# A change to a kernel

A Trainium2 kernel in raw Bass for eight cores. Each change is traced through the code before it is run; then its result is given, and at the end why.

## The inputs

From the reference program:

~~~python
kernel_name = 'mk_sandwich_d1_jaxref_1024_491c61'
def setup_inputs(seed: int = 0):
    np.random.seed(seed)
    _w = jnp.asarray
    def _L0_attn_setup():
        import jax, jax.numpy as jnp
        import numpy as np
        HEADS = 8
        K_SIZE = 64
        key = jax.random.key(seed)
        k1, k2, k3, k4 = jax.random.split(key, 4)
        B, C, D = (4, 2048, 1024)
        return {'x': jax.random.normal(k1, (B, C, D), dtype=jnp.float32), 'Mq': jax.random.normal(k2, (D, HEADS * K_SIZE), dtype=jnp.float32) * 0.02, 'Mk': jax.random.normal(k3, (D, HEADS * K_SIZE), dtype=jnp.float32) * 0.02, 'Mv': jax.random.normal(k4, (D, 1024), dtype=jnp.float32) * 0.02}
    _L0_attn_in = _L0_attn_setup()
    def _L0_ffn_setup():
        import jax, jax.numpy as jnp
        import numpy as np
        DIM = 1024
        HIDDEN = 3072
        SCALE = 1.0 / 127.0
        def _dequant(w_int, dtype):
            return w_int.astype(dtype) * jnp.asarray(SCALE, dtype)
        key = jax.random.key(seed)
        k_x, k_g, k_u, k_d = jax.random.split(key, 4)
        x = jax.random.normal(k_x, (4, 2048, DIM), dtype=jnp.float32)
        w_gate = jax.random.randint(k_g, (HIDDEN, DIM), -127, 128, dtype=jnp.int32)
        w_up = jax.random.randint(k_u, (HIDDEN, DIM), -127, 128, dtype=jnp.int32)
        w_down = jax.random.randint(k_d, (DIM, HIDDEN), -127, 128, dtype=jnp.int32)
        return {'x': x, 'w_gate': w_gate, 'w_up': w_up, 'w_down': w_down}
    _L0_ffn_in = _L0_ffn_setup()
    _d = {
        "L0_attn_x": _L0_attn_in["x"],
        "L0_attn_Mq": _L0_attn_in["Mq"],
        "L0_attn_Mk": _L0_attn_in["Mk"],
        "L0_attn_Mv": _L0_attn_in["Mv"],
        "L0_ffn_w_gate": _L0_ffn_in["w_gate"],
        "L0_ffn_w_up": _L0_ffn_in["w_up"],
        "L0_ffn_w_down": _L0_ffn_in["w_down"],
    }
    _x0 = _d["L0_attn_x"]
    _d["L0_attn_x"] = jax.random.normal(jax.random.fold_in(jax.random.key(seed), 1), (16, 2048, 1024), dtype=_x0.dtype)
    del _x0
    return _d
~~~

## The kernel

This version passes the check below. Parts that the changes do not touch are left out, as marked.

~~~python
import numpy as np
from collections import namedtuple
from contextlib import ExitStack
import concourse.bass as bass
import concourse.mybir as mybir
from concourse.bass_utils import run_bass_kernel_spmd
from concourse.alu_op_type import AluOpType
F32 = mybir.dt.float32
BF16 = mybir.dt.bfloat16
I32 = mybir.dt.int32
AF = mybir.ActivationFunctionType
AL = AluOpType
NB = 2
D = 1024
HID = 3072
NHT = 24
NBLK = 8
NKT = 256
ROW = 1088
EPS = 1e-5
EPS4 = 1e-5 * (254.0 * 127.0 * 127.0) ** 2
LEAD = 42
WD_EARLY = 10
SLOTS_PER_BLK = 32
Slot = namedtuple("Slot", "kind T blk which i g j c bank before eng count")
def slot_order():
    def tp(T):
        return ("tp", T, T // 4, None, None, None, None, None)
    def qk(blk, which, i):
        return ("qk", None, blk, which, i, None, None, None)
    def qkn(blk, which, i, g):
        return ("qkn", None, blk, which, i, g, None, None)
    def val(blk, j, c):
        return ("v", None, blk, None, None, None, j, c)
    ahead = [tp(T) for T in range(4)]
    ahead += [qk(0, w, i) for w in range(2) for i in range(4)]
    ahead += [tp(4), tp(5)]
    halves = [[qkn(1, w, i, g) for w in range(2) for i in range(4)] for g in range(2)]
    ahead += halves[0][:6] + [tp(6)] + halves[0][6:7] + [tp(7)] + halves[0][7:] + halves[1]
    n = 0
    for blk in range(2):
        for c in range(2):
            for j in range(4):
                if n in (8, 10, 12, 14):
                    ahead.append(tp(4 + n // 2))
                ahead.append(val(blk, j, c))
                n += 1
    for blk in (2, 3):
        keys = [qk(blk, w, i) for w in range(2) for i in range(4)]
        vals = [val(blk, j, c) for j in range(4) for c in range(2)]
        for u, unit in enumerate(keys + vals if blk == 2 else vals + keys):
            if u % 4 == 2:
                ahead.append(tp(4 * (blk + 1) + u // 4))
            ahead.append(unit)
    units = []
    for part in ((4, 5), (6,), (7,)):
        units += [qk(blk, w, i) for blk in part for w in range(2) for i in range(4)]
        units += [val(blk, j, c) for blk in part for j in range(4) for c in range(2)]
    turn_at = {u: 20 + i for i, u in enumerate((1, 3, 5, 6, 25, 27, 29, 30, 33, 37, 41, 45))}
    steps, at = [], 0
    turned2 = 0
    for K in range(LEAD):
        upto = 64 * (K + 1) // LEAD
        step = []
        for u in range(at, upto):
            step.append(units[u])
            if u in turn_at:
                step.append(tp(turn_at[u]))
        if turned2 < 4 and K == (30, 32, 39, 40)[turned2]:
            step.insert(1, ("tp2", turned2, None, None, None, None, None, None))
# ... lines 71 to 74 left out
def slot_table():
    ahead, steps = slot_order()
    table, last, count = [], {}, {"dve": 0, "act": 0}
    def add(what, bank, eng):
        count[eng] += 1
        table.append(Slot(*what, bank, last.get(bank), eng, count[eng]))
        last[bank] = len(table) - 1
    n = k = 0
    for what in ahead:
        if what[0] == "tp":
            add(what, 4 + k % 4, "dve")
            k += 1
# ... lines 87 to 91 left out
    for step in steps:
        first = len(table)
        turns = any(what[0] in ("tp", "tp2") for what in step)
        for k, what in enumerate(step):
            two = not turns and len(step) > 1
            eng = "dve" if what[0] in ("tp", "tp2") or two and k == 0 else "act"
            add(what, 2 + n % 2, eng)
            n += 1
        of_step.append(range(first, len(table)))
    return table, len(ahead), of_step, [last[b] for b in (0, 1)], [last[b] for b in range(4, 8)]
SLOTS, NAHEAD, STEP_SLOTS, LAST_O, LAST_S = slot_table()
NSLOT = len(SLOTS)
TP_AT = {s.T: p for p, s in enumerate(SLOTS) if s.kind == "tp"}
TP2_AT = {s.T: p for p, s in enumerate(SLOTS) if s.kind == "tp2"}
FIRST_V = {s.blk: p for p, s in reversed(list(enumerate(SLOTS))) if s.kind == "v"}
LAST_UNIT = {s.blk: p for p, s in enumerate(SLOTS) if s.kind not in ("tp", "tp2")}
DIRECT = (8, 22)
def v_loads(K, c):
    return sum(k >= DIRECT[c] for k in range(K % 6, K + 1, 6))
def qk_slots(blk, which):
    return [p for p, s in enumerate(SLOTS) if s.blk == blk and s.which == which]
def v_slots(pair, half):
    return [p for p, s in enumerate(SLOTS) if s.kind == "v" and s.blk // 2 == pair and s.j % 2 == half]
STATS_AT, NORM_AT = {}, {}
for _T in range(32):
# ... lines 117 to 121 left out
    else:
        _s, _n = TP_AT[_T] - 5, TP_AT[_T] - 2
    STATS_AT.setdefault(_s, []).append(_T)
    NORM_AT.setdefault(_n, []).append(_T)
LN_EVEN = {18: [("stat", 0, 0)], 19: [("stat", 0, 1)], 20: [("stat", 1, 0), ("var", None, 0)],
           21: [("stat", 1, 1), ("var", None, 1)], 22: [("res", None, 0)], 23: [("res", None, 1)],
           24: [("st3", None, 0)], 25: [("st3", None, 1), ("out", None, 0)], 26: [("out", None, 1)]}
LN_ODD = {18: [("stat", 0, 0), ("stat", 0, 1)],
# ... lines 130 to 132 left out
TURN_EVEN, TURN_ODD = {26: 0, 27: 1}, {23: 0, 24: 1}
SCALE_EVEN, SCALE_ODD = {21: (0,), 22: (1,)}, {20: (0, 1)}
def group_of(K):
    G = (K - 18) // 16
    return (G, K - 16 * G) if 0 <= G < 16 else (None, None)
def ln_steps(K):
    G, off = group_of(K)
    return [] if G is None else [(G, *step) for step in (LN_EVEN, LN_ODD)[G % 2].get(off, [])]
def ln_scales(K):
    G, off = group_of(K)
    return [] if G is None else [(G, d) for d in (SCALE_EVEN, SCALE_ODD)[G % 2].get(off, ())]
def turn_of(K):
    G, off = group_of(K)
    d = None if G is None else (TURN_EVEN, TURN_ODD)[G % 2].get(off)
    return None if d is None or G < 2 else 2 * G + d
def av_of(K):
    if not 4 <= K < NKT + 4:
        return []
    lo = 4 * (K // 4 - 1) + 2 * (K % 2)
    return [(lo, K % 4 // 2), (lo + 1, K % 4 // 2)]
def av_count(K, c):
    return 8 * (K // 4) + 4 * c + K % 4 + 1
def unload_of(K):
    if K < 6 or K > NKT + 4 or K % 2:
        return None
    return (K // 4 - 1, 0) if K % 4 == 2 else (K // 4 - 2, 1)
def build():
    nc = bass.Bass("TRN2", target_bir_lowering=False, dynamic_dma_scratch_size=16384)
    x_hbm = nc.dram_tensor("x", [NB, 2048, D], F32, kind="ExternalInput").ap()
    mq_hbm = nc.dram_tensor("mq", [D, 512], F32, kind="ExternalInput").ap()
    mk_hbm = nc.dram_tensor("mk", [D, 512], F32, kind="ExternalInput").ap()
    mv_hbm = nc.dram_tensor("mv", [D, D], F32, kind="ExternalInput").ap()
    gu_hbm = nc.dram_tensor("gu", [NHT, 128, 2048], I32, kind="ExternalInput").ap()
    wd_hbm = nc.dram_tensor("wd", [NHT, 128, 1024], I32, kind="ExternalInput").ap()
    out_hbm = nc.dram_tensor("out", [NB, 2048, D], F32, kind="ExternalOutput").ap()
    gu_bf = nc.dram_tensor("gu_bf", [NHT, 128, 2, ROW], BF16, kind="Internal").ap()
    qk_d = nc.dram_tensor("qk_d", [16, 128, 2048], BF16, kind="Internal").ap()
    v_d = nc.dram_tensor("v_d", [2 * NB, 2, 128, 4096], BF16, kind="Internal").ap()
    es = ExitStack()
    def sb(name, shape, dt, scope=es):
        return scope.enter_context(nc.sbuf_tensor(name, shape, dt))
    def pt(name, shape, dt):
        return es.enter_context(nc.psum_tensor(name, shape, dt))
    def sem(name):
        return es.enter_context(nc.semaphore(name))
    q_xl = [sem(f"q_xl{i}") for i in range(4)]
    q_w = [sem(f"q_w{i}") for i in range(6)]
    q_qks = [sem(f"q_qks{i}") for i in range(NBLK)]
    q_vs = [sem(f"q_vs{i}") for i in range(4)]
    q_qk = [sem(f"q_qk{i}") for i in range(2)]
    q_v = [sem(f"q_v{i}") for i in range(12)]
    q_x1 = [sem(f"q_x1{i}") for i in range(8)]
    q_conv = [sem(f"q_conv{i}") for i in range(NHT)]
    q_wgu = [sem(f"q_wgu{i}") for i in range(4)]
    q_wd = sem("q_wd")
    q_out = [sem(f"q_out{i}") for i in range(8)]
    pe_slot, pe_s, pe_av = sem("pe_slot"), sem("pe_s"), sem("pe_av")
    pe_gate, pe_up, pe_dn, pe_x2 = sem("pe_gate"), sem("pe_up"), sem("pe_dn"), sem("pe_x2")
    act_xn, act_ev, act_exp, act_tanh = sem("act_xn"), sem("act_ev"), sem("act_exp"), sem("act_tanh")
    act_sc2, act_half, act_sc4 = sem("act_sc2"), sem("act_half"), sem("act_sc4")
    dve_const, dve_chain = sem("dve_const"), sem("dve_chain")
    dve_varA, dve_varB, dve_varC = sem("dve_varA"), sem("dve_varB"), sem("dve_varC")
    dve_ev, dve_rs, dve_vs = sem("dve_ev"), sem("dve_rs"), [sem("dve_vs0"), sem("dve_vs1")]
    dve_unl, dve_res2, dve_x2, dve_x2T = sem("dve_unl"), sem("dve_res2"), sem("dve_x2"), sem("dve_x2T")
    dve_stt, dve_h, dve_half, dve_res4 = sem("dve_stt"), sem("dve_h"), sem("dve_half"), sem("dve_res4")
    pool_io, pool_rs = sem("pool_io"), sem("pool_rs")
    pool_A, pool_B, pool_C = sem("pool_A"), sem("pool_B"), sem("pool_C")
    ev_sem = {"dve": dve_ev, "act": act_ev}
    mhalf = sb("mhalf", [128, 2], F32)
    ident = sb("ident", [128, 128], BF16)
    warm = sb("warm", [128, 1], F32)
    bnB = sb("bnB", [128, 96], F32)
    mvB = sb("mvB", [128, 16], F32)
    vfB = sb("vfB", [128, 8], F32)
    rsB = sb("rsB", [128, 8], F32)
    nbB = sb("nbB", [128, 8], F32)
    bnC = sb("bnC", [128, 24], F32)
    mvC = sb("mvC", [128, 4], F32)
    vfC = sb("vfC", [128, 2], F32)
    rsC = sb("rsC", [128, 2], F32)
    nbC = sb("nbC", [128, 2], F32)
    accx = sb("accx", [128, 16], F32)
    rsx = sb("rsx", [128, 16], F32)
    E = sb("E", [128, 10 * 1024], BF16)
    vt = [sb(f"vt{i}", [128, 512], BF16) for i in range(12)]
    qk = sb("qk", [128, 2 * 3072], BF16)
    x1 = [sb(f"x1_{i}", [128, 1024], F32) for i in range(4)]
    y2 = [sb(f"y2_{i}", [128, 1024], F32) for i in range(3)]
    x2 = [sb(f"x2_{i}", [128, 1024], BF16) for i in range(2)]
    x2T = [sb("x2T0", [128, 8 * 512], BF16)]
    ramp = ExitStack()
    io_p = sb("io_p", [128, 128], F32, ramp)
    io_c = sb("io_c", [128, 128], F32, ramp)
    bnA = sb("bnA", [128, 48], F32, ramp)
    mvA = sb("mvA", [128, 8], F32, ramp)
    vfA = sb("vfA", [128, 4], F32, ramp)
    rsA = sb("rsA", [128, 4], F32, ramp)
    nbA = sb("nbA", [128, 4], F32, ramp)
    xl = [sb(f"xl{i}", [128, 1024], F32, ramp) for i in range(4)]
    xn = [sb(f"xn{i}", [128, 1024], BF16, ramp) for i in range(4)]
    wq = sb("wq", [128, 8 * 512], BF16, ramp)
    wk = sb("wk", [128, 8 * 512], BF16, ramp)
    wv = sb("wv", [128, 8 * 1024], BF16, ramp)
    xnT = [sb(f"xnT{i}", [128, 8 * 512], BF16, ramp) for i in range(2)]
    vst = [sb(f"vst{i}", [128, 4096], BF16, ramp) for i in range(4)]
    qst = [sb(f"qst{i}", [128, 2048], BF16, ramp) for i in range(2)]
    kst = [sb(f"kst{i}", [128, 2048], BF16, ramp) for i in range(2)]
    ramp.close()
    th = sb("th", [128, 512], F32)
    wgu = [sb(f"wgu{i}", [128, 2048], BF16) for i in range(4)]
    wd = sb("wd_sb", [128, NHT * 1024], BF16)
    hT = sb("hT", [128, NHT * 512], BF16)
    y4 = [sb(f"y4_{i}", [128, 1024], F32) for i in range(2)]
    x1 += [sb(f"x1_{i}", [128, 1024], F32) for i in range(4, 8)]
    x2T += [sb("x2T1", [128, 8 * 512], BF16)]
    with ExitStack() as early:
        turned = [early.enter_context(nc.psum_tensor(f"tp{i}", [128, 1024], BF16)) for i in range(8)]
    O = [pt(f"O{i}", [128, 512], F32) for i in range(2)]
    F = [pt(f"F{i}", [128, 512], F32) for i in range(2)]
    S = pt("S", [128, 2048], F32)
    BANKS = O + F
    def gate_bank(n, ht):
        return O[0] if n == NBLK - 1 and ht % 2 else F[0]
    def xnT_part(T):
        return bass.AP(xnT[T // 4 % 2], 128 * (T % 4), [[4096, 128], [512, 8], [1, 128]])
    def x2T_part(n):
        return bass.AP(x2T[n // 4 % 2], 128 * (n % 4), [[4096, 128], [512, 8], [1, 128]])
    def x_tile(T):
        return x1[T] if T < 4 else xl[T % 4]
    def v_slot(K, c):
        return 6 * c + K % 6
    def y2_half(G, c, d):
        return y2[(2 * G + c) % 3][:, 512 * d:512 * (d + 1)]
    def copied_to(s):
        if s.kind == "tp":
            return xnT_part(s.T), turned[s.bank][:, :]
        if s.kind == "tp2":
            return x2T_part(s.T), turned[s.bank][:, :]
        if s.kind == "v":
            st = vst[2 * (s.blk // 2 % 2) + s.j % 2]
            return (bass.AP(st, 2048 * s.c + 256 * (s.blk % 2) + 128 * (s.j // 2),
                            [[4096, 128], [512, 4], [1, 128]]), BANKS[s.bank][:, :])
        if s.blk == 0:
            return (bass.AP(qk, 1024 * s.which + 256 * s.i, [[6144, 128], [3072, 2], [1, 256]]),
                    BANKS[s.bank][:, :])
        st = (qst, kst)[s.which][s.blk % 2]
        if s.kind == "qkn":
            lo = 1024 * s.g + 256 * s.i
            return st[:, lo:lo + 256], BANKS[s.bank][:, 0:256]
        return bass.AP(st, 256 * s.i, [[2048, 128], [1024, 2], [1, 256]]), BANKS[s.bank][:, :]
    def wait_copied(eng, slots):
        for who in ("dve", "act"):
            n = max([SLOTS[p].count for p in slots if SLOTS[p].eng == who], default=0)
            if n:
                eng.wait_ge(ev_sem[who], n)
    def wait_staging(eng, s):
        if s.kind in ("qk", "qkn") and s.blk >= 3:
            eng.wait_ge(q_qks[s.blk - 2], 32)
        if s.kind == "v" and s.blk >= 4:
            eng.wait_ge(dve_vs[s.blk // 2 % 2], DIRECT[s.blk // 2 % 2])
            eng.wait_ge(q_vs[2 * (s.blk // 2 % 2) + s.j % 2], 16)
    def wait_ramp(eng):
        eng.wait_ge(pe_slot, NSLOT)
        for blk in (6, 7):
            eng.wait_ge(q_qks[blk], 32)
        for i in range(4):
            eng.wait_ge(q_vs[i], 32)
    def ffn_of(s):
        return s // SLOTS_PER_BLK, s % SLOTS_PER_BLK
    with nc.Block("main") as block:
        @block.tensor
        def _(t):
            t.wait_ge(dve_const, 3)
            def slot_ready(p):
                s = SLOTS[p]
                if s.before is not None:
                    wait_copied(t, [s.before])
                if s.kind == "tp":
                    t.wait_ge(act_xn, s.T + 1)
                elif s.kind == "tp2":
                    t.wait_ge(dve_x2, s.T + 1)
                elif s.kind == "qkn":
                    wait_copied(t, [TP_AT[4 * s.blk + 2 * s.g + j] for j in range(2)])
                elif s.kind == "qk":
                    wait_copied(t, [TP_AT[4 * s.blk + j] for j in range(4)])
                else:
                    wait_copied(t, [TP_AT[4 * s.blk + s.j]])
                    t.wait_ge(q_w[4 + s.c], 16)
            def turn(bank, tile):
                for dt in range(8):
                    mm = t.transpose(bank[:, 128 * dt:128 * (dt + 1)], tile[:, 128 * dt:128 * (dt + 1)],
                                     ident[:, :])
                return mm
            def turn_x2(n, u, m):
                t.wait_ge(dve_x2, n + 1)
                if u <= NHT:
                    t.wait_ge(dve_h, NHT * (m // 8) + u)
                elif u % 2 == 0:
                    t.wait_ge(dve_half, m // 2)
                else:
                    t.wait_ge(act_half, m // 2 + 1)
                turn(turned[2 if u > NHT and u % 2 else 3], x2[n % 2]).then_inc(pe_x2, 1)
            def slot(p):
                s = SLOTS[p]
                slot_ready(p)
                if s.kind == "tp2":
                    return turn(turned[s.bank], x2[s.T % 2]).then_inc(pe_slot, 1)
                if s.kind == "tp":
                    return turn(turned[s.bank], xn[s.T % 4]).then_inc(pe_slot, 1)
                bank = BANKS[s.bank]
                for dt in range(8):
                    if s.kind == "v":
                        lo = 512 * dt + 128 * s.j
                        mm = t.matmul(bank[:, :], xnT[s.blk % 2][:, lo:lo + 128],
                                      wv[:, 1024 * dt + 512 * s.c:1024 * dt + 512 * (s.c + 1)],
                                      start=dt == 0, stop=dt == 7)
                    else:
                        w, lo = (wq, wk)[s.which], 512 * dt + 128 * s.i
                        at, n = (512 * dt, 512) if s.kind == "qk" else (512 * dt + 256 * s.g, 256)
                        mm = t.matmul(bank[:, 0:n], w[:, lo:lo + 128], xnT[s.blk % 2][:, at:at + n],
                                      start=dt == 0, stop=dt == 7)
                mm.then_inc(pe_slot, 1)
            def block0(which, rows, half):
                w, p = (wq, wk)[which], 4 + 4 * which
                at, n = (0, 512) if half is None else (256 * half, 256)
                for dt in rows:
                    if dt % 4 == 0:
                        t.wait_ge(q_w[2 * which + dt // 4], 16)
                    for i in range(4):
                        if dt == 0:
                            wait_copied(t, [s for s in (SLOTS[p + i].before,) if s is not None])
                        mm = t.matmul(BANKS[SLOTS[p + i].bank][:, at:at + n],
                                      w[:, 512 * dt + 128 * i:512 * dt + 128 * (i + 1)],
                                      xnT[0][:, 512 * dt + at:512 * dt + at + n],
                                      start=dt == 0 and not half, stop=dt == 7 and half != 0)
                        if dt == 7 and half != 0:
                            mm.then_inc(pe_slot, 1)
            def warm_up(n):
                for _ in range(n):
                    t.matmul(S[:, 1536:2048], ident[:, :], vt[0][:, :], start=True, stop=True)
# ... lines 373 to 426 left out
            def up(n, ht):
                i = NHT * n + ht
                if ht:
                    t.wait_ge(dve_h, i)
                elif n:
                    t.wait_ge(dve_half, 4 * n)
                for dt in range(8):
                    mm = t.matmul(F[1][:, :], wgu[i % 4][:, 1024 + 128 * dt:1024 + 128 * (dt + 1)],
                                  x2T[n % 2][:, 512 * dt:512 * (dt + 1)], start=dt == 0, stop=dt == 7)
                mm.then_inc(pe_up, 1)
# ... lines 437 to 458 left out
            slot(1)
            wait_copied(t, [TP_AT[0], TP_AT[1]])
            block0(0, range(4), 0)
            slot(2)
            slot(3)
            block0(0, range(4, 8), 0)
            wait_copied(t, [TP_AT[2], TP_AT[3]])
            block0(0, range(8), 1)
            block0(1, range(8), None)
            for p in range(12, NAHEAD):
                slot(p)
            for K in range(LEAD):
                av = av_of(K)
                for k, p in enumerate(STEP_SLOTS[K]):
                    slot(p)
                    if p + 1 in STEP_SLOTS[K] and SLOTS[p + 1].kind in ("qk", "v") and av:
                        values(*av.pop(0))
                for K_, c in av:
                    values(K_, c)
                scores(K)
            for s in range(SLOTS_PER_BLK * NBLK):
                K = s + LEAD
                n, u = ffn_of(s)
                av = av_of(K)
                if turn_of(K - 1) and u > NHT:
                    t.wait_ge(dve_x2T, turn_of(K - 1) - 3)
                if turn_of(K):
                    turn_x2(turn_of(K), u, 8 * n + max(u - NHT, 0))
                if u < NHT:
                    gate(n, u)
                else:
                    down(n, (u - NHT) // 2, u % 2, 0)
                if av:
                    values(*av[0])
                if u < NHT and turn_of(K):
                    t.wait_ge(dve_x2T, turn_of(K) - 3)
                if u < NHT:
                    up(n, u)
                else:
                    down(n, (u - NHT) // 2, u % 2, 1)
                if av:
                    values(*av[1])
                if K < NKT:
                    scores(K)
        @block.scalar
        def _(a):
            a.wait_ge(dve_const, 1)
            a.activation(warm[:, :], mhalf[:, 0:1], AF.Identity, bias=mhalf[:, 1:2], scale=mhalf[:, 0:1])
            def normalize(T):
                if T >= 4:
                    a.wait_ge(pe_slot, TP_AT[T - 4] + 1)
                a.wait_ge(pool_A, T + 1)
                a.activation(xn[T % 4][:, :], x_tile(T)[:, :], AF.Identity, bias=nbA[:, T % 4:T % 4 + 1],
                             scale=rsA[:, T % 4:T % 4 + 1]).then_inc(act_xn, 1)
            def load_x(T):
                a.dma_start(xl[T % 4][:, :],
                            x_hbm[T // 16, 128 * (T % 16):128 * (T % 16 + 1), :]).then_inc(q_xl[T % 4], 16)
            def copy_slot(p):
                for T in NORM_AT.get(p, []):
                    normalize(T)
                    if 12 <= T + 4 < 32:
                        a.wait_ge(act_xn, T + 1)
                        load_x(T + 4)
                s = SLOTS[p]
                if s.eng == "act":
                    dst, src = copied_to(s)
                    wait_staging(a, s)
                    a.wait_ge(pe_slot, p + 1)
                    a.copy(dst, src).then_inc(act_ev, 1)
            def exponential(K):
                if not 0 <= K < NKT:
                    return
                to = bass.AP(E, 1024 * (K % 4), [[10240, 128], [1024 * (4 + K % 6 - K % 4), 2], [1, 1024]])
                a.wait_ge(pe_s, K + 1)
                a.activation(to, S[:, :], AF.Exp, scale=0.125,
                             accum_out=accx[:, K % 16:K % 16 + 1]).then_inc(act_exp, 1)
            def scale2(G, d):
                s = 2 * (G % 2) + d
                a.wait_ge(pool_B, 4 * G + d + 1)
                for c in range(2):
                    part = y2_half(G, c, d)
                    a.activation(part, part, AF.Identity, bias=nbB[:, s:s + 1],
                                 scale=rsB[:, s:s + 1]).then_inc(act_sc2, 1)
            def scale4(m):
                s = m % 2
                a.wait_ge(pool_C, m + 1)
                a.activation(y4[s][:, :], y4[s][:, :], AF.Identity, bias=nbC[:, s:s + 1],
                             scale=rsC[:, s:s + 1]).then_inc(act_sc4, 1)
            for p in range(NAHEAD):
                copy_slot(p)
            for K in range(LEAD):
                exponential(K - 1)
                for G, d in ln_scales(K):
                    scale2(G, d)
                for p in STEP_SLOTS[K]:
                    copy_slot(p)
            for s in range(SLOTS_PER_BLK * NBLK):
                K = s + LEAD
                n, u = ffn_of(s)
                exponential(K - 1)
                if u < NHT:
                    i = NHT * n + u
                    if i:
                        a.wait_ge(dve_h, i)
                    else:
                        a.wait_ge(act_xn, 32)
                    a.wait_ge(pe_gate, i + 1)
                    a.activation(th[:, :], gate_bank(n, u)[:, :], AF.Tanh,
                                 scale=1.0 / 254.0).then_inc(act_tanh, 1)
                for G, d in ln_scales(K):
                    scale2(G, d)
                if u == 1 and n:
                    scale4(4 * n - 1)
                if u > NHT + 1 and u % 2:
                    scale4(4 * n + (u - NHT) // 2 - 1)
                if u >= NHT and u % 2 == 0:
                    m = 4 * n + (u - NHT) // 2
                    if m < 4 * NBLK - 1:
                        if m >= 2:
                            a.wait_ge(dve_res4, m - 1)
                        a.wait_ge(pe_dn, 2 * m + 1)
                        a.copy(y4[m % 2][:, 0:512], F[0][:, :]).then_inc(act_half, 1)
            m = 4 * NBLK - 1
            a.wait_ge(pool_C, m + 1)
            a.wait_ge(dve_res4, m - 1)
            a.activation(y4[m % 2][:, 0:512], F[0][:, :], AF.Identity, bias=nbC[:, m % 2:m % 2 + 1],
                         scale=rsC[:, m % 2:m % 2 + 1]).then_inc(act_sc4, 1)
        @block.vector
        def _(v):
            chain = [0]
            def statistics(left, right, bn, mv, vf, s, eps, out):
                for half, part in ((0, left), (1, right)):
                    if part is not None:
                        o = 12 * s + 6 * half
                        v.bn_stats(bn[:, o:o + 6], part).then_inc(dve_chain, 1)
                        chain[0] += 1
                v.wait_ge(dve_chain, chain[0])
                v.bn_aggr(mv[:, 2 * s:2 * s + 2], bn[:, 12 * s:12 * s + 12]).then_inc(dve_chain, 1)
                chain[0] += 1
                v.wait_ge(dve_chain, chain[0])
                v.tensor_scalar(vf[:, s:s + 1], mv[:, 2 * s + 1:2 * s + 2], eps, None,
                                AL.add).then_inc(out, 1)
            def statistics1(T):
                if T < 4:
                    v.wait_ge(q_x1[T], 16)
                else:
                    v.wait_ge(q_xl[T % 4], 16 * (T // 4))
                x_ = x_tile(T)
                statistics(x_[:, 0:512], x_[:, 512:1024], bnA, mvA, vfA, T % 4, EPS, dve_varA)
            def copy_slot(p):
                for T in STATS_AT.get(p, []):
                    statistics1(T)
                s = SLOTS[p]
                if s.eng == "dve":
                    dst, src = copied_to(s)
                    wait_staging(v, s)
                    v.wait_ge(pe_slot, p + 1)
                    v.tensor_copy(dst, src).then_inc(dve_ev, 1)
            def unload(Q, c):
                G, u = Q // 4, 2 * (Q // 4) + c
                v.wait_ge(pe_av, av_count(4 * Q + 3, c))
                for d in range(2):
                    part = y2_half(G, c, d)
                    if Q % 4 == 0:
                        if u >= 3:
                            v.wait_ge(dve_res2, 4 * ((u - 3) // 2) + 2 * d + (u - 3) % 2 + 1)
                        v.tensor_copy(part, O[d][:, :]).then_inc(dve_unl, 1)
                    else:
                        v.wait_ge(dve_unl, 2 * (2 * (Q - 1) + c) + d + 1)
                        v.tensor_tensor(part, part, O[d][:, :], AL.add).then_inc(dve_unl, 1)
            def scale_values(K, c):
                if not 0 <= K < NKT:
# ... lines 631 to 636 left out
                if K < DIRECT[c]:
                    st, lo = vst[2 * c + K % 2], 512 * (K % 16 // 2)
                    wait_copied(v, v_slots(c, K % 2))
                    if K >= 6:
                        v.wait_ge(pe_av, av_count(K - 6, c))
                    v.tensor_scalar(v_[:, :], st[:, lo:lo + 512], r, None, AL.mult).then_inc(dve_vs[c], 1)
                else:
                    v.wait_ge(q_v[v_slot(K, c)], 16 * v_loads(K, c))
                    v.tensor_scalar(v_[:, :], v_[:, :], r, None, AL.mult).then_inc(dve_vs[c], 1)
            def layernorm2(G, what, c, d):
                n, s = 2 * G + d, 2 * (G % 2) + d
                xt = x1[n % 8]
                if what == "stat":
                    o = 12 * s + 6 * c
                    v.wait_ge(dve_unl, 2 * (2 * (4 * G + 3) + c) + d + 1)
                    v.bn_stats(bnB[:, o:o + 6], y2_half(G, c, d)).then_inc(dve_chain, 1)
                    chain[0] += 1
                elif what == "var":
                    statistics(None, None, bnB, mvB, vfB, s, EPS, dve_varB)
                elif what == "res":
                    v.wait_ge(q_x1[n % 8], 16 * (n // 8 + 1))
                    v.wait_ge(act_sc2, 4 * G + 2 * d + 2)
                    for c_ in range(2):
                        part = xt[:, 512 * c_:512 * (c_ + 1)]
                        v.tensor_tensor(part, part, y2_half(G, c_, d), AL.add).then_inc(dve_res2, 1)
                elif what == "st3":
                    v.wait_ge(dve_res2, 4 * G + 2 * d + 2)
                    statistics(xt[:, 0:512], xt[:, 512:1024], bnB, mvB, vfB, 4 + s, EPS, dve_varB)
                else:
                    v.wait_ge(pool_B, 4 * G + 2 + d + 1)
                    if 2 <= n < 6:
                        v.wait_ge(pe_slot, TP2_AT[n - 2] + 1)
                    elif n >= 6:
                        v.wait_ge(pe_x2, n - 5)
                    v.tensor_scalar(x2[d][:, :], xt[:, :], mvB[:, 2 * (4 + s):2 * (4 + s) + 1],
                                    rsB[:, 4 + s:5 + s], AL.subtract, AL.mult).then_inc(dve_x2, 1)
            def copy_x2T(n, bank):
                if n == 4:
                    wait_ramp(v)
                v.wait_ge(pe_x2, n - 3)
                v.tensor_copy(x2T_part(n), turned[bank][:, :]).then_inc(dve_x2T, 1)
            def residual4(m):
                v.wait_ge(act_sc4, m + 1)
                v.tensor_tensor(x1[m % 8][:, :], x1[m % 8][:, :], y4[m % 2][:, :],
                                AL.add).then_inc(dve_res4, 1)
            def right_statistics(m):
                v.wait_ge(dve_half, m + 1)
                s = m % 2
                v.bn_stats(bnC[:, 12 * s + 6:12 * s + 12], y4[s][:, 512:1024]).then_inc(dve_chain, 1)
                chain[0] += 1
                statistics(None, None, bnC, mvC, vfC, s, EPS4, dve_varC)
            def left_statistics(m, src):
                o = 12 * (m % 2)
                v.bn_stats(bnC[:, o:o + 6], src).then_inc(dve_chain, 1)
                chain[0] += 1
            v.memset(mhalf[:, :], -0.5).then_inc(dve_const, 1)
            v.wait_ge(pool_io, 2)
            v.tensor_tensor(ident[:, :], io_p[:, :], io_c[:, :], AL.is_equal).then_inc(dve_const, 1)
            v.memset(vt[0][:, :], 1.0).then_inc(dve_const, 1)
            for p in range(NAHEAD):
# ... lines 697 to 706 left out
            for s in range(SLOTS_PER_BLK * NBLK):
                K = s + LEAD
# ... lines 709 to 725 left out
                if u < NHT:
                    i = NHT * n + u
                    v.wait_ge(act_tanh, i + 1)
                    v.scalar_tensor_tensor(th[:, :], th[:, :], 1.0, gate_bank(n, u)[:, :],
                                           AL.add, AL.mult).then_inc(dve_stt, 1)
                    if i == 0:
                        v.wait_ge(pe_slot, NSLOT)
                    v.wait_ge(dve_stt, i + 1)
                    v.wait_ge(pe_up, i + 1)
                    v.tensor_tensor(hT[:, 512 * u:512 * (u + 1)], th[:, :], F[1][:, :],
                                    AL.mult).then_inc(dve_h, 1)
                elif half == 0:
                    if j:
                        right_statistics(m - 1)
                elif m < 4 * NBLK - 1:
                    v.wait_ge(act_half, m + 1)
                    left_statistics(m, y4[m % 2][:, 0:512])
                    v.wait_ge(pe_dn, 2 * m + 2)
                    v.tensor_copy(y4[m % 2][:, 512:1024], F[1][:, :]).then_inc(dve_half, 1)
            m = 4 * NBLK - 1
            s = m % 2
            residual4(m - 1)
            v.wait_ge(pe_dn, 2 * m + 1)
            left_statistics(m, F[0][:, :])
            v.wait_ge(pe_dn, 2 * m + 2)
            v.bn_stats(bnC[:, 12 * s + 6:12 * s + 12], F[1][:, :]).then_inc(dve_chain, 1)
            chain[0] += 1
            statistics(None, None, bnC, mvC, vfC, s, EPS4, dve_varC)
            v.wait_ge(pool_C, m + 1)
            v.wait_ge(dve_res4, m - 1)
            v.tensor_scalar(y4[s][:, 512:1024], F[1][:, :], mvC[:, 2 * s:2 * s + 1], rsC[:, s:s + 1],
                            AL.subtract, AL.mult).then_inc(dve_half, 1)
            v.wait_ge(dve_half, m + 1)
            v.tensor_tensor(x1[m % 8][:, 512:1024], x1[m % 8][:, 512:1024], y4[s][:, 512:1024],
                            AL.add).then_inc(dve_res4, 1)
            v.wait_ge(act_sc4, m + 1)
            v.tensor_tensor(x1[m % 8][:, 0:512], x1[m % 8][:, 0:512], y4[s][:, 0:512],
                            AL.add).then_inc(dve_res4, 1)
        @block.gpsimd
        def _(g):
            roots = [0]
            def root(rs, vf, s):
                g.tensor_tensor(rs[:, s:s + 1], vf[:, s:s + 1], mhalf[:, 0:1], AL.pow).then_inc(pool_rs, 1)
                roots[0] += 1
            def shift(nb, mv, rs, s, out):
                g.wait_ge(pool_rs, roots[0])
                g.tensor_scalar(nb[:, s:s + 1], mv[:, 2 * s:2 * s + 1], rs[:, s:s + 1], -1.0,
                                AL.mult, AL.mult).then_inc(out, 1)
            def layernorm1(T):
                g.wait_ge(dve_varA, T + 1)
                root(rsA, vfA, T % 4)
                shift(nbA, mvA, rsA, T % 4, pool_A)
            def layernorm2(G, what, d):
                s = 2 * (G % 2) + d
                if what == "var":
                    g.wait_ge(dve_varB, 4 * G + d + 1)
                    root(rsB, vfB, s)
                    shift(nbB, mvB, rsB, s, pool_B)
                else:
                    g.wait_ge(dve_varB, 4 * G + 2 + d + 1)
                    g.tensor_tensor(rsB[:, 4 + s:5 + s], vfB[:, 4 + s:5 + s], mhalf[:, 0:1],
                                    AL.pow).then_inc(pool_B, 1)
            def layernorm4(m):
                g.wait_ge(dve_varC, m + 1)
                root(rsC, vfC, m % 2)
                shift(nbC, mvC, rsC, m % 2, pool_C)
            def load_w(q, w, src, cols, rows, part):
                lo, n = rows
                at, width = part
                g.dma_start(
                    bass.AP(w, lo * cols + at, [[8 * cols, 128], [cols, n], [1, width]]),
                    bass.AP(src.tensor, 128 * lo * cols + at, [[cols, 128], [128 * cols, n], [1, width]]),
                ).then_inc(q_w[q], 16)
            def convert(c):
                g.dma_start(
                    bass.AP(gu_bf.tensor, c * 256 * ROW, [[2 * ROW, 128], [ROW, 2], [1, 1024]]),
                    bass.AP(gu_hbm.tensor, c * 262144, [[2048, 128], [1024, 2], [1, 1024]]),
                ).then_inc(q_conv[c], 16)
            def load_wd(c):
                g.dma_start(wd[:, 1024 * c:1024 * (c + 1)], wd_hbm[c, :, :]).then_inc(q_wd, 16)
            def after_slot(p):
                for T in STATS_AT.get(p, []):
                    if T >= 4:
                        layernorm1(T)
                c = converted_at.get(p)
                if c is not None:
                    g.wait_ge(pe_slot, p)
                    convert(c)
            ahead_units = [p for p in range(NAHEAD) if SLOTS[p].kind != "tp"]
            beside_units = [p for p in range(NAHEAD, NSLOT) if SLOTS[p].kind != "tp"]
            converted_at = {ahead_units[24 + 4 * c]: c for c in range(12)}
            converted_at.update({beside_units[2 + 4 * c]: 12 + c for c in range(12)})
            g.iota(io_p[:, :], pattern=[[0, 128]], base=0, channel_multiplier=1,
                   allow_small_or_imprecise_dtypes=True).then_inc(pool_io, 1)
            g.iota(io_c[:, :], pattern=[[1, 128]], base=0, channel_multiplier=0,
                   allow_small_or_imprecise_dtypes=True).then_inc(pool_io, 1)
            g.wait_ge(dve_const, 1)
            g.wait_ge(q_x1[0], 16)
            load_w(0, wq, mq_hbm, 512, (0, 4), (0, 512))
# ... lines 825 to 838 left out
            for K in range(LEAD):
# ... lines 840 to 844 left out
                if K >= LEAD - WD_EARLY // 2:
                    g.wait_ge(pe_slot, max(TP_AT[31], qk_slots(7, 1)[-1]) + 1)
                    for c in range(2):
                        load_wd(2 * (K - LEAD) + WD_EARLY + c)
            for s in range(SLOTS_PER_BLK * NBLK):
                K = s + LEAD
# ... lines 851 to 865 left out
        def _(sp):
            def load_x(T):
                if T < 4:
                    dst, q = x1[T], q_x1[T]
                else:
                    dst, q = xl[T % 4], q_xl[T % 4]
                    if T >= 8:
                        sp.wait_ge(act_xn, T - 3)
                sp.dma_start(dst[:, :], x_hbm[T // 16, 128 * (T % 16):128 * (T % 16 + 1), :]).then_inc(q, 16)
            def store_qk(blk, which):
                st = (qst, kst)[which][blk % 2]
                wait_copied(sp, qk_slots(blk, which))
                sp.dma_start(
                    bass.AP(qk_d.tensor, 2 * blk * 128 * 2048 + 1024 * which,
                            [[2048, 128], [128 * 2048, 2], [1, 1024]]),
                    bass.AP(st, 0, [[2048, 128], [1024, 2], [1, 1024]])).then_inc(q_qks[blk], 16)
            def store_v(pair, half):
                i = 2 * (pair % 2) + half
                wait_copied(sp, v_slots(pair, half))
                sp.dma_start(v_d[pair, half, :, :], vst[i][:, :]).then_inc(q_vs[i], 16)
            def load_qk(G):
                base = 3072 * (G % 2)
                if G >= 2:
                    sp.wait_ge(q_qks[G // 2], 32)
                    sp.wait_ge(pe_s, 16 * (G - 1))
                    sp.dma_start(qk[:, base:base + 2048], qk_d[G, :, :]).then_inc(q_qk[G % 2], 16)
                for lo in (0, 64):
                    k = (qk_d[G, 64 - lo:128 - lo, 1024:2048] if G >= 2 else
                         qk[64 - lo:128 - lo, base + 1024:base + 2048])
                    sp.dma_start(qk[lo:lo + 64, base + 2048:base + 3072], k).then_inc(q_qk[G % 2], 16)
            def load_v(K, c):
                if not DIRECT[c] <= K < NKT:
                    return
                b, tile, i = K // 128, K % 16, v_slot(K, c)
                sp.wait_ge(q_vs[2 * c + tile % 2], 16 * (b + 1))
                if K >= 6:
                    sp.wait_ge(pe_av, av_count(K - 6, c))
                lo = 512 * (tile // 2)
                sp.dma_start(vt[i][:, :], v_d[2 * b + c, tile % 2, :, lo:lo + 512]).then_inc(q_v[i], 16)
            def load_x1(n):
                if n >= 8:
                    sp.wait_ge(q_out[n % 8], 16 * (n // 8))
                sp.dma_start(x1[n % 8][:, :],
                             x_hbm[n // 16, 128 * (n % 16):128 * (n % 16 + 1), :]).then_inc(q_x1[n % 8], 16)
            def load_wgu(i):
                ht = i % NHT
                if i < NHT:
                    sp.wait_ge(q_conv[ht], 16)
                if i >= 4:
                    sp.wait_ge(pe_up, i - 3)
                sp.dma_start(bass.AP(wgu[i % 4], 0, [[2048, 128], [1024, 2], [1, 1024]]),
                             gu_bf[ht, :, :, 0:1024]).then_inc(q_wgu[i % 4], 16)
            def store_out(m):
                sp.wait_ge(dve_res4, m + 1)
                sp.dma_start(out_hbm[m // 16, 128 * (m % 16):128 * (m % 16 + 1), :],
                             x1[m % 8][:, :]).then_inc(q_out[m % 8], 16)
            for T in range(4):
                load_x(T)
            sp.wait_ge(q_w[1], 16)
            load_x(4)
            load_x(5)
            sp.wait_ge(q_w[2], 16)
            load_x(6)
            load_x(7)
            sp.wait_ge(q_w[5], 16)
            for T in range(8, 12):
                load_x(T)
            wait_copied(sp, qk_slots(0, 1))
            load_qk(0)
            load_qk(1)
            store_qk(1, 0)
            store_qk(1, 1)
            store_v(0, 0)
            store_v(0, 1)
            for blk in (2, 3):
                store_qk(blk, 0)
                store_qk(blk, 1)
            for K in range(LEAD):
                if K % 16 == 0 and K >= 16:
                    load_qk(K // 16 + 1)
                for p in STEP_SLOTS[K]:
                    s = SLOTS[p]
                    if s.kind == "qk" and s.i == 3:
                        store_qk(s.blk, s.which)
                    if p == FIRST_V[4]:
                        store_v(1, 0)
                        store_v(1, 1)
                    if p == LAST_UNIT[5]:
                        store_v(2, 0)
                        store_v(2, 1)
                    if p == LAST_UNIT[7]:
                        store_v(3, 0)
                        store_v(3, 1)
                for K_, c in av_of(K):
                    load_v(K_ + 6, c)
                if K >= LEAD - 4:
                    i = K - (LEAD - 4)
                    if i == 0:
                        sp.wait_ge(act_xn, 32)
                        sp.wait_ge(pe_slot, TP_AT[31] + 1)
                    load_wgu(i)
            for s in range(SLOTS_PER_BLK * NBLK):
                K = s + LEAD
                n, u = ffn_of(s)
                if K % 16 == 0 and K // 16 + 1 < 16:
                    load_qk(K // 16 + 1)
                if K % 16 == 12 and 44 <= K < NKT:
                    if K == 44:
                        wait_ramp(sp)
                    load_x1(2 * (K // 16))
                    load_x1(2 * (K // 16) + 1)
                av = av_of(K)
                if av:
                    load_v(av[0][0] + 6, av[0][1])
                if u < NHT and NHT * n + u + 4 < NHT * NBLK:
                    load_wgu(NHT * n + u + 4)
                if av:
                    load_v(av[1][0] + 6, av[1][1])
                if u in (0, 2) and n:
                    store_out(4 * n - (2 if u == 0 else 1))
                if u >= NHT + 4 and u % 2 == 0:
                    store_out(4 * n + (u - NHT) // 2 - 2)
            m = 4 * NBLK - 1
            store_out(m - 1)
            for lo in (512, 0):
                sp.wait_ge(dve_res4, m + (1 if lo else 2))
                sp.dma_start(out_hbm[m // 16, 128 * (m % 16):128 * (m % 16 + 1), lo:lo + 512],
                             x1[m % 8][:, lo:lo + 512]).then_inc(q_out[m % 8], 16)
            for i in range(8):
                sp.wait_ge(q_out[i], 16 * (4 + (i == m % 8)))
    es.close()
    return nc
_CACHE = {}
def kernel(L0_attn_x, L0_attn_Mq, L0_attn_Mk, L0_attn_Mv,
           L0_ffn_w_gate, L0_ffn_w_up, L0_ffn_w_down):
    x = np.ascontiguousarray(np.asarray(L0_attn_x, dtype=np.float32))
    mq = np.ascontiguousarray(np.asarray(L0_attn_Mq, dtype=np.float32))
    mk = np.ascontiguousarray(np.asarray(L0_attn_Mk, dtype=np.float32))
    mv = np.ascontiguousarray(np.asarray(L0_attn_Mv, dtype=np.float32))
    wg = np.asarray(L0_ffn_w_gate, dtype=np.int32).reshape(NHT, 128, 8, 128)
    wu = np.asarray(L0_ffn_w_up, dtype=np.int32).reshape(NHT, 128, 8, 128)
    gu = np.ascontiguousarray(np.stack([wg, wu], axis=1).transpose(0, 4, 1, 3, 2)).reshape(NHT, 128, 2048)
    wd = np.asarray(L0_ffn_w_down, dtype=np.int32).reshape(D, NHT, 128)
    wd = np.ascontiguousarray(wd.transpose(1, 2, 0))
    if "nc" not in _CACHE:
        _CACHE["nc"] = build()
# ... lines 1012 to 1021 left out
~~~

## The check

Each version is built for the chip and then run in the instruction-level simulator with its race detector on. The run must end, and the outputs must be finite and agree with the reference within bounds. A version can fail by a data race, a semaphore race, a deadlock, NaN or inf, wrong values, a read of memory that it has not written, or a refusal by the build. The simulator fills memory that was never written with NaN and refuses most reads of bytes that still belong to an earlier tile.

## Change 1, to the kernel above

~~~diff
--- before.py
+++ after.py
@@ -20,6 +20,7 @@
 EPS = 1e-5
 EPS4 = 1e-5 * (254.0 * 127.0 * 127.0) ** 2
 LEAD = 42
+POOL_XN = 20
 WD_EARLY = 10
 SLOTS_PER_BLK = 32
 Slot = namedtuple("Slot", "kind T blk which i g j c bank before eng count")
@@ -196,6 +197,7 @@
     dve_unl, dve_res2, dve_x2, dve_x2T = sem("dve_unl"), sem("dve_res2"), sem("dve_x2"), sem("dve_x2T")
     dve_stt, dve_h, dve_half, dve_res4 = sem("dve_stt"), sem("dve_h"), sem("dve_half"), sem("dve_res4")
     pool_io, pool_rs = sem("pool_io"), sem("pool_rs")
+    pool_xn = sem("pool_xn")
     pool_A, pool_B, pool_C = sem("pool_A"), sem("pool_B"), sem("pool_C")
     ev_sem = {"dve": dve_ev, "act": act_ev}
     mhalf = sb("mhalf", [128, 2], F32)
@@ -308,7 +310,10 @@
                 if s.before is not None:
                     wait_copied(t, [s.before])
                 if s.kind == "tp":
-                    t.wait_ge(act_xn, s.T + 1)
+                    if s.T < POOL_XN:
+                        t.wait_ge(act_xn, s.T + 1)
+                    else:
+                        t.wait_ge(pool_xn, s.T - POOL_XN + 1)
                 elif s.kind == "tp2":
                     t.wait_ge(dve_x2, s.T + 1)
                 elif s.kind == "qkn":
@@ -515,10 +520,16 @@
                             x_hbm[T // 16, 128 * (T % 16):128 * (T % 16 + 1), :]).then_inc(q_xl[T % 4], 16)
             def copy_slot(p):
                 for T in NORM_AT.get(p, []):
+                    if T >= POOL_XN:
+                        continue
                     normalize(T)
                     if 12 <= T + 4 < 32:
                         a.wait_ge(act_xn, T + 1)
                         load_x(T + 4)
+                s = SLOTS[p - 1]
+                if s.kind == "tp" and POOL_XN <= s.T < 28:
+                    a.wait_ge(pool_xn, s.T - POOL_XN + 1)
+                    load_x(s.T + 4)
                 s = SLOTS[p]
                 if s.eng == "act":
                     dst, src = copied_to(s)
@@ -772,9 +783,16 @@
                 g.tensor_scalar(nb[:, s:s + 1], mv[:, 2 * s:2 * s + 1], rs[:, s:s + 1], -1.0,
                                 AL.mult, AL.mult).then_inc(out, 1)
             def layernorm1(T):
+                s = T % 4
                 g.wait_ge(dve_varA, T + 1)
-                root(rsA, vfA, T % 4)
-                shift(nbA, mvA, rsA, T % 4, pool_A)
+                root(rsA, vfA, s)
+                if T < POOL_XN:
+                    shift(nbA, mvA, rsA, s, pool_A)
+                else:
+                    g.wait_ge(pe_slot, TP_AT[T - 4] + 1)
+                    g.wait_ge(pool_rs, roots[0])
+                    g.tensor_scalar(xn[s][:, :], xl[s][:, :], mvA[:, 2 * s:2 * s + 1], rsA[:, s:s + 1],
+                                    AL.subtract, AL.mult).then_inc(pool_xn, 1)
             def layernorm2(G, what, d):
                 s = 2 * (G % 2) + d
                 if what == "var":
~~~

### Trace

1. The diff, hunk by hunk.
   - `POOL_XN = 20`: a new constant that splits the 32 first-layernorm tiles into T 0..19 and T 20..31.
   - `pool_xn = sem("pool_xn")`: one new semaphore.
   - Tensor `slot_ready`: a "tp" slot waits on `act_xn` for T < 20, else on `pool_xn` with T - 19.
   - Scalar `copy_slot`: skips `normalize(T)` and the load that follows it for T >= 20. It adds a look at `SLOTS[p - 1]` that waits on `pool_xn` and issues `load_x(s.T + 4)` for T 20..27. Touches `xl`, `q_xl`.
   - Gpsimd `layernorm1`: for T >= 20 it writes `xn[T % 4]` from `xl`, `mvA` and `rsA`, and increments `pool_xn`. `pool_A` and `nbA` are left alone there.

2. The new Pool instruction, legality. `g.tensor_scalar(xn[s][:, :], xl[s][:, :], mvA[...], rsA[...], AL.subtract, AL.mult)` has only SBUF operands. The scalars are two `[128, 1]` fp32 pointers, so they share a dtype. The vector engine already uses the same subtract/mult form for `x2`. Its value, (x - mean) * rstd, equals ACT's `x*rs + nb` with nb = -mean*rs. No fault here.

3. Who writes what Pool reads? For T = 20, s = 0.
   - `xl[0]` is filled by `load_x(20)`. ACT issues it in the loop body of T = 16 (16 < 20, `12 <= 20 < 32`) after `a.wait_ge(act_xn, 17)`.
   - DVE `statistics1(20)` waits `q_xl[0]` for 16 * 5 = 80. Loads T = 4, 8, 12, 16, 20 on that semaphore make 80.
   - Pool waits `dve_varA` for 21, which covers both the data and `mvA`.
   - `rsA` comes from Pool's own `root`, and `g.wait_ge(pool_rs, roots[0])` stands before the read. All sources are covered.

4. Can Pool overwrite `xn[0]` while PE still transposes tile 16? `g.wait_ge(pe_slot, TP_AT[T - 4] + 1)` waits for that transpose, the same condition `normalize` had. ACT's earlier write of `xn[0]` for T = 16 precedes that transpose through `act_xn` 17. Ordered.

5. Could the reload of `xl` overtake Pool's read? For T = 20 the load of tile 24 follows `a.wait_ge(pool_xn, 1)`. Pool is the only incrementer, in tile order, so value 1 means tile 20 is done. DVE's reads of tile 20 ended before `dve_varA` 21, on which that Pool instruction waited. For T = 27 the wait is 8 and the load is tile 31, the last one. Loads 24..31 are each issued once, since T 20..27 no longer issue in the NORM_AT loop.

6. Could `mvA` or `rsA` be overwritten under Pool's read? DVE's `bn_aggr` for tile 24 needs `q_xl[0]` at 96, hence load 24, hence `pool_xn` 1. Pool's `root` for tile 24 needs `dve_varA` 25, later still. For the crossover, `root(20)` overwrites `rsA[0]` last read by ACT for tile 16; load 20 followed `act_xn` 17, and `dve_varA` 21 follows load 20. Closed.

7. What does `SLOTS[p - 1]` give at p = 0? It gives the table's last slot. The guard admits only tiles 20..27, and `turn_at` places those at units 1 to 30 of 64, so the last slot cannot match. No effect.

8. Does the later load stall DVE in a cycle? The load for T + 4 is now issued when ACT reaches `TP_AT[T] + 1`, while DVE asks for tile T + 4 at `TP_AT[T + 4] - 5` (the printed else branch of STATS_AT).
   - Tiles 20 and 24 are at units 1 and 25, far apart.
   - Tiles 24 and 28 are at units 25 and 33: eight units and four turns, so about twelve slots. DVE asks about seven slots after 24, and ACT loads one slot after it.
   - PE needs `pool_xn` for tile 24, whose statistics come five slots before. No cycle in this window.

9. The tensor wait: tile 20 waits `pool_xn` 1 and tile 31 waits 12. Pool's `layernorm1` runs for each of 20..31 from `after_slot`. The Pool loop lines that call it for the steps are partly left out, and the diff does not alter them. The counts agree.

10. Next, every other wait on `act_xn`, since the number of its increments changed. Its only increment is in `normalize`: `.then_inc(act_xn, 1)`. `normalize` is called only from scalar `copy_slot`, now guarded by `if T >= POOL_XN: continue`. The scalar block is printed in full. The final value is therefore 20, where it was 32.

11. The waits that remain:
    - sync `load_x`, T 8..11: `sp.wait_ge(act_xn, T - 3)`, at most 8. Met.
    - scalar loads for T 8..19: at most 20. Met.
    - sync at K = 38 (`K >= LEAD - 4`, i = 0): `sp.wait_ge(act_xn, 32)`.
    - scalar at s = 0: `if i: ... else: a.wait_ge(act_xn, 32)`.
    
    The diff's hunks touch neither of the last two.

12. Is 32 reachable by another route? `pool_xn` is a separate semaphore, and Pool's new instruction increments only that one. No printed line raises `act_xn` otherwise, and the scalar engine is its only incrementer. At K = 38 the sync queue stops at 20 of 32, so `load_wgu(0)` is never issued. The gate weights for the first feed-forward block never arrive, and the value and x1 loads behind on that queue do not issue either.

13. The scalar queue independently stops at s = 0 on the same value, before its first Tanh, so `act_tanh` stays 0. DVE then waits `act_tanh` 1 for ever, and `dve_h` never rises. SP's `store_out` never becomes possible.

14. Does something fail sooner? Up to K = 38 the accesses in steps 3 to 7 are ordered by waits. The `xn` and `xl` bytes overlap tensors allocated after `ramp.close()`, but the `wgu` loads that reuse that space stand behind the blocked wait. Pool's `load_wd` waits on `pe_slot` past `TP_AT[31] + 1`; that transpose followed `pool_xn` 12, so Pool's last reads and writes were finished.

15. Weighing. The hand-over to Pool is itself well ordered and its arithmetic is right. Two unchanged waits still ask `act_xn` for 32, while the split leaves it at 20 on every schedule. The forecast is a hang: first the sync queue at K = 38, and the scalar queue at the start of the feed-forward loop.

Verdict before the run: it deadlocks (chance of passing: 2 in 100).

### Result

The version deadlocked.

~~~text
DeadlockException: Deadlock detected!
simulate(): machine quiescent with 5 timeline(s) still parked — deadlock:
  Core 0: SP is stuck at I-21373 (EventSemaphore, just before kernel.py:934): act_xn (Sem188) is 20 and must be >= 32. Everything found on this core that adds to it has run; ACT I-14007 (Activation, kernel.py:516) is the last in program order.
  Core 0: ACT is stuck at I-14310 (EventSemaphore, just before kernel.py:577): act_xn (Sem188) is 20 and must be >= 32. Everything found on this core that adds to it has run; ACT I-14007 (Activation, kernel.py:516) is the last in program order.
  Core 0: PL is stuck at I-20798 (EventSemaphore, just before kernel.py:823): q_vs2 (Sem120) is 16 and must be >= 32. SP I-21395 (DMACopy, kernel.py:903) would add 16, but comes 22 instructions after I-21373, where SP is stuck.
  Core 0: DVE is stuck at I-16479 (EventSemaphore, just before kernel.py:740): act_tanh (Sem191) is 0 and must be >= 1. ACT I-14312 (Activation, kernel.py:577) would add 1, but comes 2 instructions after I-14310, where ACT is stuck; 191 more instructions would add to it.
  Core 0: PE is stuck at I-2843 (EventSemaphore, just before kernel.py:429): q_wgu0 (Sem168) is 0 and must be >= 16. SP I-21376 (DMACopy, kernel.py:934) would add 16, but comes 3 instructions after I-21373, where SP is stuck; 47 more instructions would add to it.
~~~

## Trying a fix

Steps 10 to 13 found this: `act_xn` ends at 20, while SP and ACT both ask for 32. DVE, PE and Pool wait downstream. Both places reuse ramp memory, so each needs `act_xn` at `POOL_XN` and `pool_xn` at `32 - POOL_XN`, since Pool handled the other 12 tiles.

~~~diff
--- before.py
+++ after.py
@@ -573,5 +573,6 @@
                         a.wait_ge(dve_h, i)
                     else:
-                        a.wait_ge(act_xn, 32)
+                        a.wait_ge(act_xn, POOL_XN)
+                        a.wait_ge(pool_xn, 32 - POOL_XN)
                     a.wait_ge(pe_gate, i + 1)
                     a.activation(th[:, :], gate_bank(n, u)[:, :], AF.Tanh,
@@ -980,5 +981,6 @@
                     i = K - (LEAD - 4)
                     if i == 0:
-                        sp.wait_ge(act_xn, 32)
+                        sp.wait_ge(act_xn, POOL_XN)
+                        sp.wait_ge(pool_xn, 32 - POOL_XN)
                         sp.wait_ge(pe_slot, TP_AT[31] + 1)
                     load_wgu(i)
~~~

ACT supplies 20 increments and Pool 12, so both pairs of waits can be met. They still cover every reader of `xl` and writer of `xn` before `th` and `wgu` reuse the bytes. Pool's normalizations need nothing from the feed-forward loop, so no cycle is added. The remaining risk is an ordering in left-out lines that the early stop hid; the printed waits make that unlikely. Chance of passing: 91 in 100.

The patched version passed the check.

The run confirms that the two stale totals stopped the kernel. It does not test either hunk alone, and the patched version was not run on a chip. The patch cures the fault and gives up nothing of the change: Pool still normalizes tiles 20 to 31. On SP the added `pool_xn` wait asks for nothing later than the existing `pe_slot` wait, since PE's turn of tile 31 already follows that count. On ACT the `pe_gate` wait that follows covers it in the same way, since PE issues its first gate after that turn. So neither place needed the `pool_xn` wait for its order, contrary to what was said before the run; it only states the condition directly.

## Why change 1 failed

The rule comes from the code and the message: a wait above the total of all increments never ends. Before the change all 32 tiles raised one semaphore in `normalize`, so both waits could be met and also showed that the reads of `xl` were over. A chip would hang too; the Trainium skill's hang-debugging page lists unsatisfiable semaphore waits as a cause.

The trace in hindsight. The forecast was right, and steps 10 to 13 decided it. The message confirms both stops, and also that DVE parks on `act_tanh`. Recounted: `q_xl[0]` reaches 80 at tile 20 and 96 at tile 24, tile 31 waits `pool_xn` 12, and tiles 24 and 28 turn at units 25 and 33, twelve slots apart. Step 9 rested partly on left-out Pool lines. The patched version passes, which settles in the simulator the doubts of steps 2 to 8 about the Pool operands, the `xl` reload and a stall in the turn window. The trace did not name Pool's park on `q_vs2`.

To carry over. When part of a loop's work moves to another engine with its own semaphore, recount the old semaphore's final total and check every wait on it in all engine blocks, including late waits that use the full count as a sign that a buffer is free.
